# A change to a kernel

A Trainium2 kernel in raw Bass. Each change is traced through the code before it is run; then its result is given, and at the end why.

## The inputs

The reference program's inputs, by name, type and shape:

~~~text
x: float32 [3125, 32]
src: int32 [50000]
dst: int32 [50000]
edge_attr_32: float32 [50000, 32]
edge_attr_4: float32 [50000, 4]
edge_weight1: float32 [50000, 1]
L0_gnn_W1: float32 [32, 64]
L0_gnn_b1: float32 [64]
L0_gnn_W2: float32 [64, 256]
L0_gnn_b2: float32 [256]
L0_gnn_si_w0: float32 [8, 8]
L0_gnn_si_w1: float32 [8, 8]
L1_gnn_Wl: float32 [3, 32, 256]
L1_gnn_bl: float32 [3, 256]
L1_gnn_Wr: float32 [3, 32, 256]
L1_gnn_br: float32 [3, 256]
L1_gnn_att: float32 [3, 8, 32]
L1_gnn_conv_bias: float32 [3, 32]
L1_gnn_bn_gamma: float32 [3, 32]
L1_gnn_bn_beta: float32 [3, 32]
~~~

## The kernel

This version passes the check below. Parts that the changes do not touch are left out, as marked.

~~~python
import concourse.bass as bass
from concourse import mybir
from contextlib import ExitStack
F32 = mybir.dt.float32
BF16 = mybir.dt.bfloat16
I32 = mybir.dt.int32
ALU = mybir.AluOpType
ACT = mybir.ActivationFunctionType
AX = mybir.AxisListType
P = 128
N, E, C = 3125, 50000, 32
NB = 25
NP = NB * P
REAL = N - (NB - 1) * P
CH = 16
J = 25
T = CH * J
EP = T * P
CE = J * P
H, HC = 8, 256
ROW = C + H
VW = HC + 2 * H
MW = C + 1
ST = 4
NS = T // ST
ITEMS = NS + NB - 1
# ... lines 27 to 32 stand in the diff
C110 = 3.0 ** -0.5
SI = 8.0 ** -0.5
GATHER = 16
class Chain:
    def __init__(self, eng, sem):
        self.eng, self.sem, self.n, self.base = eng, sem, 0, None
    def value(self):
        return self.n if self.base is None else self.base + self.n
    def mark(self, ins):
        ins.then_inc(self.sem, 1)
        self.n += 1
        return self.value()
    def link(self, ins):
        self.mark(ins)
        self.eng.wait_ge(self.sem, self.value())
    def enter(self, i, start, per):
        self.out, self.per = self.n, per
        self.base, self.n = i * per + (self.out - start * per), 0
    def leave(self, rounds):
        assert self.n == self.per, (self.n, self.per)
        self.n, self.base = self.out + self.per * rounds, None
def build(nc, A, out):
    ctx = ExitStack()
    with ctx, nc.allow_non_contiguous_dma(reason="small vectors and list transposes"):
        def sb(name, shape, dt=F32):
            return ctx.enter_context(nc.sbuf_tensor(name, shape, dt))
        def dram(name, shape, dt=F32):
            return nc.dram_tensor(name, shape, dt, kind="Internal").ap()
# ... lines 61 to 66 stand in the diff
        pens_d = dram("pens_d", (P, 2))
        carry_d = dram("carry_d", (H, 2, CH))
        walk_d = dram("walk_d", (2, P))
        ident = sb("ident", [P, P])
        ones = sb("ones", [P, P])
        iota_f = sb("iota_f", [P, P])
        iota_i = sb("iota_i", [P, P], I32)
        part_f = sb("part_f", [P, 1])
# ... lines 75 to 77 left out
        srcf, dstf = src_all[:, 0:T], dst_all[:, 0:T]
# ... lines 79 to 82 left out
        walk_t = sb("walk_t", [1, P], I32)
        walk_b = sb("walk_b", [1, P], I32)
        base128 = sb("base128", [P, P])
# ... lines 86 to 91 left out
        xsr = sb("xsr", [P, T, MW])
        pm = sb("pm", [P, T, 2 * H])
        ring = sb("ring", [P, 2, CH, 2 * ROW])
        gate = sb("gate", [P, 2])
        stage = sb("stage", [P, 2, 2 * CH], I32)
        work = sb("work", [P, 8192 + CE])
        logit = work[:, 8192:8192 + CE]
        slotV = work[:, 0:2 * ST * VW].rearrange("p (s t w) -> p s t w", s=2, t=ST)
        slotO = work[:, 2 * ST * VW:2 * ST * (VW + P)].rearrange("p (s t w) -> p s t w", s=2, t=ST)
# ... lines 101 to 103 left out
        drel = sb("drel", [P, 2, ST])
        small = sb("small", [P, 1024])
# ... lines 106 to 108 left out
        wz = sb("wz", [C + 1, HC + 2 * H])
        attb = sb("attb", [P, HC])
        attc = sb("attc", [P, 2])
        attp = sb("attp", [P, 2, P])
        bz = sb("bz", [P, 4])
        wlr = sb("wlr", [P, 2, C])
        vecs = sb("vecs", [P, 4, HC])
        w1_sb = sb("w1_sb", [C, MLP])
        b1_sb = sb("b1_sb", [MLP, 1])
# ... lines 118 to 123 stand in the diff
        RE = work[:, 2048:4096].rearrange("p (s h e) -> p s h e", s=2, h=2)
        LIN = work[:, 4096:4352].rearrange("p (s e) -> p s e", s=2)
        XP = work[:, 4352:6400].rearrange("p (s q g r) -> p s q g r", s=2, q=4, g=4)
        EA = work[:, 0:1024].rearrange("p (s c k) -> p s c k", s=2, k=C)
        EAT = work[0:C, 1024:2048].rearrange("p (s e) -> p s e", s=2)
        H1T = work[0:MLP + 1, 2048:3072].rearrange("p (s e) -> p s e", s=2)
        COEF = work[:, 3072:3840].rearrange("p (c r i) -> p c r i", c=CH, r=6)
        PROD = work[:, 3840:5376].rearrange("p (s t r) -> p s t r", s=2, t=2)
# ... lines 132 to 136 left out
        class Phase:
# ... lines 138 to 141 left out
            def sem(self, name):
                self.sems.append(nc.alloc_semaphore(name=f"{name}_{names[0]}"))
                return self.sems[-1]
            def block(self):
                return self.ctx.enter_context(nc.Block())
# ... lines 147 to 152 left out
        with Phase() as ph:
            s_x, s_pads, s_pool, s_dma, s_c = (ph.sem(n) for n in ("x_in", "pads_set", "pool_step", "pad_copies", "dve_step"))
# ... lines 155 to 158 left out
            def _(e):
                ch = Chain(e, s_pool)
                ch.link(e.memset(ident[:, :], 0.0))
                ch.link(e.affine_select(out=ident[:, :], in_=ident[:, :], compare_op=ALU.not_equal, fill=1.0,
                                        base=0, pattern=[[-1, P]], channel_multiplier=1))
                ch.link(e.memset(nodemask[:, :], 1.0))
                ch.link(e.affine_select(out=nodemask[:, NB - 1:NB], in_=nodemask[:, NB - 1:NB], compare_op=ALU.is_gt,
                                        fill=0.0, base=REAL, pattern=[[0, 1]], channel_multiplier=-1))
                ch.link(e.iota(iota_i[:, :], pattern=[[1, P]], base=0, channel_multiplier=0))
                ch.link(e.tensor_copy(iota_f[:, :], iota_i[:, :]))
                ch.link(e.iota(iota_i[:, 0:1], pattern=[[0, 1]], base=0, channel_multiplier=1))
                ch.link(e.tensor_copy(part_f[:, :], iota_i[:, 0:1]))
            @block.vector
            def _(e):
                ch = Chain(e, s_c)
                v = nc.vector
                v.memset(padi, PAD_NODE).then_inc(s_pads, 1)
                v.memset(minus, -1).then_inc(s_pads, 1)
                v.memset(work[:, 0:C], 0.0).then_inc(s_pads, 1)
                v.memset(ones[:, :], 1.0)
                v.memset(src_all[:, T:], 0.0)
# ... lines 180 to 186 stand in the diff
            def _(e):
                e.wait_ge(s_pads, 5)
                e.wait_ge(s_c, 1)
                n = 0
                pads = EP + 1 - E
                e.dma_start(dst_pad[0:1].rearrange("(a n) -> a n", a=1), minus).then_inc(s_dma, 16)
                e.dma_start(dst_pad[1:E + 1], A["dst"]).then_inc(s_dma, 16)
                e.dma_start(src_pad[0:E], A["src"]).then_inc(s_dma, 16)
                n = 3
                for o in range(0, pads, 1024):
                    w = min(1024, pads - o)
                    e.dma_start(dst_pad[1 + E + o:1 + E + o + w].rearrange("(a n) -> a n", a=1), padi[:, 0:w]).then_inc(s_dma, 16)
                    w = min(1024, EP - E - o)
# ... lines 200 to 208 stand in the diff
                e.dma_start(b1_sb[:, :], A["L0_gnn_b1"].rearrange("(p a) -> p a", a=1)).then_inc(s_dma, 16)
# ... lines 210 to 216 stand in the diff
                e.wait_ge(s_dma, 16 * n)
            @block.scalar
            def _(e):
                e.wait_ge(s_pads, 3)
                k = 0
# ... lines 222 to 229 stand in the diff
            s_conv = ph.sem("lists_float")
            block = ph.block()
            rows = [logit[0:TR, k * 512:(k + 1) * 512] for k in range(3)]
            rowsf = [logit[0:TR, (3 + k) * 512:(4 + k) * 512] if k < 3 else None for k in range(3)]
            rep = work[:, 0:CE + 2].bitcast(I32)
            repf = work[:, CE + 2:2 * CE + 4]
            lastd = small[:, 0:NS].bitcast(I32)
            key = small[:, 128:128 + NS]
            cmpk = small[:, 256:256 + NS]
            tk = small[:, 384:388]
            @block.sync
            def _(e):
# ... lines 242 to 247 stand in the diff
                e.dma_start(walk_d.rearrange("a p -> p a"), tk[:, 0:2]).then_inc(s_w, 16)
                e.dma_start(pens_d, small[:, 400:402]).then_inc(s_w, 16)
                e.wait_ge(s_w, 33)
                e.dma_start(small[0:1, 512:512 + P], walk_d[0:1, :]).then_inc(s_w, 16)
                e.dma_start(small[0:1, 640:640 + P], walk_d[1:2, :]).then_inc(s_w, 16)
                e.dma_start(base128[:, :], row_bcast(walk_d[1, :])).then_inc(s_w, 16)
                for k in range(2):
                    e.dma_start(pens[:, k, :], pens_d[:, k].rearrange("(c h) -> h c", h=H)).then_inc(s_w, 16)
                e.wait_ge(s_w, 33 + 80)
            @block.vector
            def _(e):
                v = nc.vector
                ch = Chain(e, s_c)
                e.wait_ge(s_in, 64)
                for k in range(3):
                    ch.link(v.tensor_copy(rowsf[k], rows[k].bitcast(I32)))
                v.memset(small[:, 1000:1001], 0.0).then_inc(s_conv, 1)
                ch.link(v.tensor_scalar(lastd, lastd, 7, None, ALU.arith_shift_right))
                ch.link(v.tensor_copy(key, lastd))
                ch.link(v.tensor_tensor(key, key, iota_f[:, 0:NS], ALU.add))
                ch.link(v.tensor_scalar(cmpk, key, part_f[:, 0:1], None, ALU.is_lt))
# ... lines 269 to 275 stand in the diff
                ch.link(v.tensor_tensor(work[:, 0:CE], repf[:, 1:CE + 1], repf[:, 2:CE + 2], ALU.not_equal))
                ch.link(v.tensor_scalar(end_pen[:, :], work[:, 0:CE], -BIG, None, ALU.mult))
                ch.link(v.tensor_reduce(small[:, 400:401], start_pen[:, :], AX.X, ALU.min))
                ch.link(v.tensor_reduce(small[:, 401:402], end_pen[:, :], AX.X, ALU.min))
                v.memset(small[:, 1001:1002], 0.0).then_inc(s_w, 1)
                e.wait_ge(s_t, 3)
                for k, o in enumerate((srcf, dstf, lastf)):
# ... lines 283 to 291 left out
            def _(e):
                e.wait_ge(s_conv, 1)
                for k in range(3):
                    for b in range(4):
                        last = nc.tensor.transpose(psf[:, k * 512 + b * TR:k * 512 + (b + 1) * TR],
                                                   rowsf[k][:, b * P:(b + 1) * P], ident[0:TR, 0:TR])
                    last.then_inc(s_t, 1)
        def layer_norm_relu(src, dst):
            with Phase() as ph:
                s_c, s_q = ph.sem("dve_step"), ph.sem("root")
# ... lines 302 to 320 left out
                def _(e):
                    e.wait_ge(s_c, 6)
                    nc.scalar.activation(var, var, ACT.Sqrt).then_inc(s_q, 1)
        def turn_features():
            with Phase() as ph:
                s_t = ph.sem("turned")
                s_e = ph.sem("copied")
# ... lines 328 to 330 left out
                def _(e):
                    nc.vector.memset(featT[C:C + 1, :], 1.0)
                @block.tensor
                def _(e):
                    for g, w in groups:
                        for b in range(w):
                            last = nc.tensor.transpose(ps[0:C, g // 4, b * P:(b + 1) * P], feat[:, g + b, :], ident[:, :])
                        last.then_inc(s_t, 1)
                @block.scalar
                def _(e):
                    for g, w in groups:
                        e.wait_ge(s_t, g // 4 + 1)
                        nc.scalar.activation(featT[0:C, g * P:(g + w) * P], ps[0:C, g // 4, 0:w * P], ACT.Copy).then_inc(s_e, 1)
        def write_tables(both):
            with Phase() as ph:
                s_o = ph.sem("tables_out")
                block = ph.block()
                @block.sync
                def _(e):
                    e.dma_start(table_src.rearrange("(b p) c -> p b c", p=P), tabs[:, :, :]).then_inc(s_o, 16)
                    if both:
                        e.dma_start(table_dst.rearrange("(b p) c -> p b c", p=P), tabd[:, :, :]).then_inc(s_o, 16)
                    e.wait_ge(s_o, 32 if both else 16)
# ... lines 354 to 357 left out
        def gather_program(e, s_ready, s_gath, s_gate, both):
            def window(par, need):
                e.wait_ge(s_ready[par], need)
                e.tensor_tensor(gate[:, par:par + 1], ones[:, 0:1], ones[:, 0:1], ALU.add).then_inc(s_gate, 1)
                for c in range(CH):
                    for k, tab in ((0, table_src), (1, table_dst))[:2 if both else 1]:
                        e.indirect_dma_start(
                            out=ring[:, par, c, k * ROW:(k + 1) * ROW], out_offset=None, in_=tab[:, :],
                            in_offset=bass.IndirectOffsetOnAxis(ap=stage[:, par, k * CH + c:k * CH + c + 1], axis=0),
# ... lines 367 to 384 left out
        def first(x):
            return isinstance(x, int)
        def wait(e, sem, x):
            if not (isinstance(x, int) and x <= 0):
                e.wait_ge(sem, x)
        layer_norm_relu(xres, feat)
        with Phase() as ph:
            s_c = ph.sem("dve_step")
            block = ph.block()
            @block.vector
            def _(e):
                ch = Chain(e, s_c)
                ch.link(nc.vector.memset(tabs[:, :, :], 0.0))
                ch.link(nc.vector.tensor_copy(tabs[:, :, 0:C], feat[:, :, :]))
                ch.link(nc.vector.memset(work[:, 2048:3072], 1.0))
                for par in range(2):
                    nc.vector.tensor_copy(stage[:, par, 0:CH], src_jc[:, par, :])
        write_tables(False)
        GW = CH * GATHER
        with Phase() as ph:
            s_ready = [ph.sem("staged0"), ph.sem("staged1")]
            s_gath = [ph.sem("gathered0"), ph.sem("gathered1")]
            s_gate = ph.sem("gate_passed")
# ... lines 408 to 412 left out
            def _(e):
                gather_program(e, s_ready, s_gath, s_gate, False)
            @block.sync
            def _(e):
                ea_v = ea32_pad.rearrange("(c j p) k -> j p c k", c=CH, p=P)
                def window(j, par, i):
                    wait(e, s_t, 4 * j - 4 if not first(j) or j >= 2 else 0)
                    e.dma_start(EA[:, par, :, :], ea32_rows(j)).then_inc(s_ea[par], 16)
                def ea32_rows(j):
                    if first(j):
                        return ea_v[j]
                    return ea_v[bass.ds(j, 1)].rearrange("a p c k -> (a p) c k")
                pairs(e, window)
            @block.tensor
            def _(e):
                def turn(j, par, i, g):
# ... lines 429 to 431 left out
                    for k in range(4):
                        last = nc.tensor.transpose(ps[0:C, g % 2, k * P:(k + 1) * P], EA[:, par, 4 * g + k, :], ident[:, :])
# ... lines 434 to 438 left out
                def weights(j, g):
                    e.wait_ge(s_hr, 4 * j + g + 1)
                    wait(e, s_pr, 8 * j + 2 * g - 2)
                    for k in range(4):
                        last = nc.tensor.matmul(ps[:, 4 + 2 * (g % 2) + k // 2, (k % 2) * HC:(k % 2 + 1) * HC],
# ... lines 444 to 455 left out
            def _(e):
                def window(j, par, i):
                    for g in range(4):
                        e.wait_ge(s_t, 4 * j + g + 1)
                        wait(e, s_h, 4 * j + g - 1)
                        nc.scalar.activation(EAT[:, g % 2, :], ps[0:C, g % 2, :], ACT.Copy).then_inc(s_tc, 1)
                        e.wait_ge(s_h, 4 * j + g + 1)
                        wait(e, s_w, 8 * j + 2 * g - 2)
                        nc.scalar.activation(H1T[0:MLP, g % 2, :], ps[0:MLP, 2 + g % 2, :], ACT.Relu,
                                             bias=b1_sb[:, :]).then_inc(s_hr, 1)
                pairs(e, window)
            @block.vector
            def _(e):
                v = nc.vector
                ch = Chain(e, s_c)
                v.memset(small[:, 0:1], 0.0).then_inc(s_ready[0], 1)
                v.memset(small[:, 1:2], 0.0).then_inc(s_ready[1], 1)
                per = 2 * (14 + 8 * 3)
                def window(j, par, i):
                    at = bass.ds(j, 1) if not first(j) else slice(j, j + 1)
# ... lines 476 to 489 left out
                    if not (first(j) and j + 2 >= J):
                        e.wait_ge(s_gate, j + 1)
                        v.tensor_copy(stage[:, par, 0:CH], src_next[:, at, :].rearrange("p a c -> p (a c)")).then_inc(s_ready[par], 1)
                    for u in range(8):
# ... lines 494 to 504 left out
                        last = v.tensor_tensor(pr[:, :, 320:384].rearrange("p t (k o) -> p t k o", o=MUL),
                                               W[:, :, 192:256].rearrange("p t (k o) -> p t k o", o=MUL),
                                               cf[:, :, 40:48, None].to_broadcast([P, 2, MUL, MUL]), ALU.mult)
                        last.then_inc(s_pr, 1)
                        e.wait_ge(s_pr, 8 * j + u + 1)
                        v.tensor_reduce(RED[:, 2 * u:2 * u + 2, :, :].rearrange("p t r o -> p (t r) o"),
                                        pr.rearrange("p t (r i o) -> p (t r) o i", i=MUL, o=MUL), AX.X, ALU.add).then_inc(s_red, 1)
                    e.wait_ge(s_red, 8 * j + 8)
                    msg = xsr[:, :, :].rearrange("p (c j) k -> p j c k", j=J)[:, at, :, :].rearrange("p a c k -> p (a c) k")
                    ch.mark(v.tensor_tensor(msg[:, :, 0:MUL], RED[:, :, 0, :], RED[:, :, 5, :], ALU.add))
                    mv = msg[:, :, MUL:C].rearrange("p c (o m) -> p c o m", m=3)
                    for m in range(3):
                        ch.link(v.tensor_tensor(TMP[:, :, :, m], RED[:, :, 1, :], sh[:, :, 1 + m:2 + m].to_broadcast([P, CH, MUL]), ALU.mult))
                    for m in range(3):
                        ch.link(v.tensor_tensor(mv[:, :, :, m], TMP[:, :, :, m], RED[:, :, 2 + m, :], ALU.add))
# ... lines 520 to 561 stand in the diff
                                                    start=(t == 0), stop=(t == ST - 1))
                        last.then_inc(s_mm, 1)
                    item(0, 0)
                    item(1, 1)
                    with e.Fori(1, ITEMS // 2) as i:
# ... lines 567 to 573 stand in the diff
            s_m, s_c = ph.sem("self"), ph.sem("dve_step")
            s_w = ph.sem("scaled")
            block = ph.block()
            @block.vector
            def _(e):
                v = nc.vector
                ch = Chain(e, s_c)
                v.tensor_scalar(siw[:, :], siw[:, :], SI, None, ALU.mult).then_inc(s_w, 1)
                ch.link(v.tensor_copy(count[:, :], acc[:, :, C]))
                ch.link(v.tensor_tensor(xres[:, :, :], xres[:, :, :], acc[:, :, 0:C], ALU.add))
                e.wait_ge(s_m, 1)
                ch.link(v.tensor_tensor(xres[:, 0:16, :], xres[:, 0:16, :], ps[:, 0, :].rearrange("p (b c) -> p b c", c=C), ALU.add))
                ch.link(v.tensor_tensor(xres[:, 16:NB, :], xres[:, 16:NB, :],
                                        ps[:, 1, 0:(NB - 16) * C].rearrange("p (b c) -> p b c", c=C), ALU.add))
            @block.tensor
            def _(e):
                e.wait_ge(s_w, 1)
                for b in range(NB):
                    last = nc.tensor.matmul(psf[:, b * C:(b + 1) * C], featT[0:C, b * P:(b + 1) * P], siw[:, :], start=True, stop=True)
                last.then_inc(s_m, 1)
        layer_norm_relu(xres, feat)
        for l in range(L):
# ... lines 596 to 599 left out
            with Phase() as ph:
                s_in, s_c = ph.sem("weights_in"), ph.sem("dve_step")
                block = ph.block()
                @block.sync
                def _(e):
                    n = 0
                    for k, w in enumerate((Wl, Wr, Wl, Wr)):
                        e.dma_start(wst[k * C:(k + 1) * C, :], w).then_inc(s_in, 16)
                    for dst_t, w, b in ((wl_aug, Wl, bl), (wr_aug, Wr, br)):
                        e.dma_start(dst_t[0:C, :], w).then_inc(s_in, 16)
                        e.dma_start(dst_t[C:C + 1, :], b.rearrange("(a n) -> a n", a=1)).then_inc(s_in, 16)
                    e.dma_start(attb[:, :], row_bcast(att)).then_inc(s_in, 16)
                    e.dma_start(attc[:, :], att.rearrange("(k p) -> p k", p=P)).then_inc(s_in, 16)
                    e.dma_start(bz[:, 0:2], bl.rearrange("(k p) -> p k", p=P)).then_inc(s_in, 16)
                    e.dma_start(bz[:, 2:4], br.rearrange("(k p) -> p k", p=P)).then_inc(s_in, 16)
                    for h in range(H):
                        e.dma_start(wlr[(h % 4) * C:(h % 4 + 1) * C, h // 4, :], Wl[:, h * C:(h + 1) * C]).then_inc(s_in, 16)
                    e.dma_start(vecs[:, 0, :], row_bcast(bl)).then_inc(s_in, 16)
                    for k, name in enumerate(("conv_bias", "bn_gamma", "bn_beta")):
                        e.dma_start(vecs[:, 1 + k, 0:C], row_bcast(A["L1_gnn_" + name][l])).then_inc(s_in, 16)
                    e.wait_ge(s_in, 16 * 24)
                @block.vector
                def _(e):
# ... lines 623 to 625 left out
                    e.wait_ge(s_in, 16 * 24)
# ... lines 627 to 640 left out
            with Phase() as ph:
                s_z, s_r, s_l, s_c, s_p = (ph.sem(n) for n in ("self_z", "self_relu", "self_logit", "dve_step", "self_prod"))
# ... lines 643 to 645 left out
                def _(e):
                    for b in range(NB):
                        wait(e, s_l, b - 1)
                        nc.tensor.matmul(ps[:, b % 2, 0:HC + 2 * H], featT[:, b * P:(b + 1) * P], wz[:, :], start=True, stop=True).then_inc(s_z, 1)
                @block.scalar
                def _(e):
                    for b in range(NB):
                        e.wait_ge(s_z, b + 1)
                        wait(e, s_l, b - 1)
                        nc.scalar.activation(rz[:, b % 2, :], ps[:, b % 2, 0:HC], ACT.Relu).then_inc(s_r, 1)
# ... lines 656 to 677 left out
            with Phase() as ph:
                s_ready = [ph.sem("staged0"), ph.sem("staged1")]
                s_gath = [ph.sem("gathered0"), ph.sem("gathered1")]
                s_gate = ph.sem("gate_passed")
# ... lines 682 to 685 left out
                def _(e):
                    gather_program(e, s_ready, s_gath, s_gate, True)
# ... lines 688 to 727 left out
                def _(e):
                    def window(j, par, i):
                        at = bass.ds(j, 1) if not first(j) else slice(j, j + 1)
# ... lines 731 to 741 left out
                        col = bass.ds(j * P, P) if not first(j) else slice(j * P, j * P + P)
# ... lines 743 to 745 left out
                def _(e):
# ... lines 747 to 749 left out
                    def window(j, par, i):
# ... lines 751 to 760 left out
                        if not (first(j) and j + 2 >= J):
                            e.wait_ge(s_gate, j + 1)
                            at = bass.ds(j, 1) if not first(j) else slice(j, j + 1)
# ... lines 764 to 767 left out
                            v.tensor_copy(stage[:, par, CH:], dst_next[:, at, :].rearrange("p a c -> p (a c)")).then_inc(s_ready[par], 1)
                    pairs(e, window)
            with Phase() as ph:
                s_c, s_d, s_e, s_t, s_o = (ph.sem(n) for n in ("dve_step", "carries", "exp", "turned", "copied"))
                block = ph.block()
                ends = small[:, 0:2]
# ... lines 774 to 778 left out
                def _(e):
# ... lines 780 to 786 left out
                    e.wait_ge(s_d, 48)
                    ch.mark(v.tensor_tensor_scan(cc[:, 0, 1:CH + 1], pens[:, 0, :], eh[:, 0, :], -BIG, ALU.add, ALU.max))
                    ch.link(v.tensor_tensor_scan(cc[:, 1, 0:CH][:, ::-1], pens[:, 1, ::-1], eh[:, 1, ::-1], -BIG, ALU.add, ALU.max))
                    e.wait_ge(s_d, 112)
# ... lines 791 to 794 left out
                    for j in range(J):
# ... lines 796 to 799 left out
                        v.tensor_tensor(pmv[:, :, H:], ps[:, j % 2, P:2 * P].rearrange("p (c h) -> p c h", h=H), lj, ALU.mult).then_inc(s_o, 1)
                @block.sync
                def _(e):
                    e.wait_ge(s_c, 5)
                    e.dma_start(ends_d, ends).then_inc(s_d, 16)
                    e.wait_ge(s_d, 16)
                    for k in range(2):
                        e.dma_start(eh[:, k, :], ends_d[:, k].rearrange("(c h) -> h c", h=H)).then_inc(s_d, 16)
                    e.wait_ge(s_c, 7)
                    e.dma_start(carry_d[:, 0, :], cc[:, 0, 0:CH]).then_inc(s_d, 16)
                    e.dma_start(carry_d[:, 1, :], cc[:, 1, 1:CH + 1]).then_inc(s_d, 16)
                    e.wait_ge(s_d, 80)
                    for k in range(2):
                        e.dma_start(carry[:, k:k + 1], carry_d[:, k, :].rearrange("h c -> c h")).then_inc(s_d, 16)
                @block.scalar
                def _(e):
                    e.wait_ge(s_c, 11)
                    nc.scalar.activation(logit[:, :], logit[:, :], ACT.Exp).then_inc(s_e, 1)
                @block.tensor
                def _(e):
                    e.wait_ge(s_e, 1)
                    for j in range(J):
                        wait(e, s_o, j - 1)
                        nc.tensor.transpose(ps[:, j % 2, 0:P], logit[:, j * P:(j + 1) * P], ident[:, :])
# ... lines 824 to 830 stand in the diff
            with Phase() as ph:
                s_c, s_x = ph.sem("dve_step"), ph.sem("exps")
                block = ph.block()
                NH = NB * H
                m1 = small[:, 0:NH].rearrange("p (b h) -> p b h", h=H)
                m2 = small[:, NH:2 * NH].rearrange("p (b h) -> p b h", h=H)
                w12 = small[:, 0:2 * NH]
                mx = small[:, 2 * NH:3 * NH].rearrange("p (b h) -> p b h", h=H)
                cb = small[:, 3 * NH:3 * NH + NB]
                @block.vector
                def _(e):
# ... lines 842 to 848 left out
                    e.wait_ge(s_x, 1)
# ... lines 850 to 863 left out
                def _(e):
                    e.wait_ge(s_c, 5)
                    nc.scalar.activation(w12, w12, ACT.Exp).then_inc(s_x, 1)
            with Phase() as ph:
                s_t, s_a, s_m, s_o = (ph.sem(n) for n in ("turned", "turned_copied", "heads", "conv"))
                block = ph.block()
                G = 5
                AT = work[:, 0:2 * G * P].rearrange("p (b k n) -> p b k n", b=G, k=2)
                @block.tensor
                def _(e):
                    for g in range(NB // G):
                        wait(e, s_a, g)
                        for b in range(G):
                            for k in range(2):
                                last = nc.tensor.transpose(psf[:, (2 * b + k) * P:(2 * b + k + 1) * P], acc[:, g * G + b, k * P:(k + 1) * P], ident[:, :])
                        last.then_inc(s_t, 1)
                        e.wait_ge(s_a, g + 1)
                        wait(e, s_o, g - 1)
                        for b in range(G):
                            for k in range(2):
                                last = nc.tensor.matmul(ps[:, 4 + g % 2, b * C:(b + 1) * C], AT[:, b, k, :], wlr[:, k, :], start=(k == 0), stop=(k == 1))
                        last.then_inc(s_m, 1)
                @block.scalar
                def _(e):
                    for g in range(NB // G):
                        e.wait_ge(s_t, g + 1)
                        wait(e, s_m, g)
                        nc.scalar.activation(AT[:, :, :, :].rearrange("p b k n -> p (b k n)"), psf[:, 0:2 * G * P], ACT.Copy).then_inc(s_a, 1)
                @block.vector
                def _(e):
                    for g in range(NB // G):
                        e.wait_ge(s_m, g + 1)
                        nc.vector.tensor_tensor(conv[:, g * G:(g + 1) * G, :], ps[:, 4 + g % 2, 0:G * C].rearrange("p (b c) -> p b c", c=C),
                                                vecs[:, 1, None, 0:C].to_broadcast([P, G, C]), ALU.add).then_inc(s_o, 1)
            with Phase() as ph:
                s_c, s_m, s_q = (ph.sem(n) for n in ("dve_step", "node_sums", "root"))
# ... lines 900 to 929 left out
                base = 4 if l < L - 1 else 3
                @block.tensor
                def _(e):
                    e.wait_ge(s_c, base)
                    nc.tensor.matmul(ps[:, 0, 0:C], ones[:, :], part, start=True, stop=True).then_inc(s_m, 1)
                    e.wait_ge(s_c, base + 5)
                    nc.tensor.matmul(ps[:, 1, 0:C], ones[:, :], part, start=True, stop=True).then_inc(s_m, 1)
                @block.scalar
                def _(e):
                    e.wait_ge(s_c, base + 6)
                    nc.scalar.activation(rstd, var, ACT.Sqrt).then_inc(s_q, 1)
# ... lines 941 to 944 left out
            def _(e):
                e.dma_start(out[0:(NB - 1) * P, :].rearrange("(b p) c -> p b c", p=P), xres[:, 0:NB - 1, :]).then_inc(s_o, 16)
                e.dma_start(out[(NB - 1) * P:N, :], xres[0:REAL, NB - 1, :]).then_inc(s_o, 16)
                e.wait_ge(s_o, 32)
# ... lines 949 to 964 left out
~~~

## The check

Each version is built for the chip and then run in the instruction-level simulator with its race detector on. The run must end, and the outputs must be finite and agree with the reference within bounds. A version can fail by a data race, a semaphore race, a deadlock, NaN or inf, wrong values, a read of memory that it has not written, or a refusal by the build. The simulator fills memory that was never written with NaN and refuses most reads of bytes that still belong to an earlier tile.

## Change 1, to the kernel above

~~~diff
--- before.py
+++ after.py
@@ -27,6 +27,7 @@
 PAD_NODE = NP - 1
 BIG = 1e30
 EPS = 1e-5
+EROW = 40
 L = 3
 MUL, MLP = 8, 64
 ALPHA = 0.25
@@ -61,6 +62,8 @@
         dst_pad = dram("dst_pad", (EP + 2,), I32)
         src_pad = dram("src_pad", (EP,), I32)
         ea32_pad = dram("ea32_pad", (EP, C))
+        ea4_pad = dram("ea4_pad", (EP, 4))
+        edge_rows = dram("edge_rows", (EP, EROW))
         table_src = dram("table_src", (NP, ROW))
         table_dst = dram("table_dst", (NP, ROW))
         ends_d = dram("ends_d", (P, 2))
@@ -118,6 +121,7 @@
         w2_sb = sb("w2_sb", [MLP + 1, HC])
         siw = sb("siw", [C, C])
         ea4 = sb("ea4", [P, T, 4])
+        unsorted = sb("unsorted", [1, 1], I32)
         ps = ctx.enter_context(nc.psum_tensor("ps", [P, 8, 512], F32))
         psf = ps[:, :, :].rearrange("p a b -> p (a b)")
         XT = work[:, 0:2048].rearrange("p (s q e) -> p s q e", s=2, e=P)
@@ -180,7 +184,7 @@
                 v.memset(dst_all[:, T:], 0.0)
                 v.memset(xsr[:, :, :], 0.0)
                 v.memset(ring[:, :, :, :], 0.0)
-                v.memset(ea4[:, :, :], 0.0).then_inc(s_pads, 1)
+                v.memset(gate[:, :], 0.0).then_inc(s_pads, 1)
                 ch.link(v.memset(xres[:, :, :], 0.0))
                 v.memset(siw[:, :], 0.0).then_inc(s_pads, 1)
             @block.sync
@@ -200,9 +204,7 @@
                     e.dma_start(src_pad[E + o:E + o + w].rearrange("(a n) -> a n", a=1), padi[:, 0:w]).then_inc(s_dma, 16)
                     n += 2
                 e.dma_start(ea32_pad[0:E, :], A["edge_attr_32"]).then_inc(s_dma, 16)
-                full = E // P
-                e.dma_start(ea4[:, 0:full, :], A["edge_attr_4"][0:full * P, :].rearrange("(t p) k -> p t k", p=P)).then_inc(s_dma, 16)
-                e.dma_start(ea4[0:E - full * P, full, :], A["edge_attr_4"][full * P:E, :]).then_inc(s_dma, 16)
+                e.dma_start(ea4_pad[0:E, :], A["edge_attr_4"]).then_inc(s_dma, 16)
                 e.dma_start(xres[:, 0:NB - 1, :], A["x"][0:(NB - 1) * P, :].rearrange("(b p) c -> p b c", p=P)).then_inc(s_dma, 16)
                 e.dma_start(xres[0:REAL, NB - 1, :], A["x"][(NB - 1) * P:N, :]).then_inc(s_dma, 16)
                 e.dma_start(w1_sb[:, :], A["L0_gnn_W1"]).then_inc(s_dma, 16)
@@ -210,7 +212,7 @@
                 e.dma_start(w2_sb[0:MLP, :], A["L0_gnn_W2"]).then_inc(s_dma, 16)
                 e.dma_start(w2_sb[MLP:MLP + 1, :], A["L0_gnn_b2"].rearrange("(a n) -> a n", a=1)).then_inc(s_dma, 16)
                 e.dma_start(siw[0:MUL, 0:MUL], A["L0_gnn_si_w0"]).then_inc(s_dma, 16)
-                n += 10
+                n += 9
                 for m in range(3):
                     e.dma_start(siw[MUL + m:C:3, MUL + m:C:3], A["L0_gnn_si_w1"]).then_inc(s_dma, 16)
                     n += 1
@@ -222,8 +224,128 @@
                 for o in range(E, EP, P):
                     w = min(P, EP - o)
                     e.dma_start(ea32_pad[o:o + w, :], work[0:w, 0:C]).then_inc(s_x, 16)
-                    k += 1
+                    e.dma_start(ea4_pad[o:o + w, :], work[0:w, 0:4]).then_inc(s_x, 16)
+                    k += 2
                 e.wait_ge(s_x, 16 * k)
+        with Phase() as ph:
+            s_in, s_c, s_m = ph.sem("lists_in"), ph.sem("dve_step"), ph.sem("counted")
+            block = ph.block()
+            here, after = (work[:, k * T:(k + 1) * T].bitcast(I32) for k in range(2))
+            @block.sync
+            def _(e):
+                for k, a in enumerate((here, after)):
+                    e.dma_start(a, dst_pad[1 + k:1 + k + EP].rearrange("(p n) -> p n", n=T)).then_inc(s_in, 16)
+            @block.vector
+            def _(e):
+                v = nc.vector
+                ch = Chain(e, s_c)
+                e.wait_ge(s_in, 32)
+                ch.link(v.tensor_tensor(work[:, 2 * T:3 * T], here, after, ALU.is_gt))
+                ch.link(v.tensor_reduce(small[:, 0:1], work[:, 2 * T:3 * T], AX.X, ALU.add))
+                e.wait_ge(s_m, 1)
+                ch.link(v.tensor_scalar(unsorted[:, :], ps[0:1, 0, 0:1], 0.0, None, ALU.is_gt))
+            @block.tensor
+            def _(e):
+                e.wait_ge(s_c, 2)
+                nc.tensor.matmul(ps[:, 0, 0:1], ones[:, :], small[:, 0:1], start=True, stop=True).then_inc(s_m, 1)
+        with Phase() as ph:
+            s_k, s_st, s_th, s_cc, s_cmp, s_row, s_idx, s_gate, s_put, s_back, s_set, s_i = (ph.sem(n) for n in (
+                "chunk_in", "tile_dst_in", "threshold_step", "chunk_step", "compared", "row_in", "rank_staged", "gate_passed",
+                "row_put", "list_back", "sort_set", "iotas"))
+            s_kc = ph.sem("keys")
+            block = ph.block()
+            key_i = work[:, 0:CE].bitcast(I32)
+            key, less, place = (work[:, k * CE:(k + 1) * CE] for k in (0, 1, 2))
+            pmf = pm[:, :, :].rearrange("p t k -> p (t k)")
+            d4, inner, chunk_of, thr, t1, cnt, rank, dcol = (pmf[:, k * T:(k + 1) * T] for k in range(8))
+            row = small[:, 0:EROW]
+            rank_i = small[:, 64:65].bitcast(I32)
+            chunk_at = small[:, 66:67]
+            KEY = 4096.0
+            @block.gpsimd
+            def _(e):
+                flag = e.value_load(unsorted[0:1, 0:1], min_val=0, max_val=1)
+                with e.If(flag > 0):
+                    e.iota(work[:, CE:CE + T].bitcast(I32), pattern=[[0, CH], [P, J]], base=0, channel_multiplier=1).then_inc(s_i, 1)
+                    e.iota(work[:, CE + T:CE + 2 * T].bitcast(I32), pattern=[[1, CH], [0, J]], base=0, channel_multiplier=0).then_inc(s_i, 1)
+                    e.iota(place.bitcast(I32), pattern=[[1, CE]], base=0, channel_multiplier=0).then_inc(s_i, 1)
+                    with e.Fori(0, T) as t:
+                        e.wait_ge(s_idx, t + 1)
+                        e.tensor_tensor(gate[:, 0:1], ones[:, 0:1], ones[:, 0:1], ALU.add).then_inc(s_gate, 1)
+                        e.indirect_dma_start(out=edge_rows[:, :], out_offset=bass.IndirectOffsetOnAxis(ap=rank_i, axis=0),
+                                             in_=row, in_offset=None).then_inc(s_put, 16)
+            @block.vector
+            def _(e):
+                v = nc.vector
+                flag = e.value_load(unsorted[0:1, 0:1], min_val=0, max_val=1)
+                with e.If(flag > 0):
+                    ch = Chain(e, s_th)
+                    e.wait_ge(s_i, 3)
+                    ch.link(v.tensor_copy(inner, work[:, CE:CE + T].bitcast(I32)))
+                    ch.link(v.tensor_copy(chunk_of, work[:, CE + T:CE + 2 * T].bitcast(I32)))
+                    ch.link(v.tensor_copy(place, place.bitcast(I32)))
+                    ch.link(v.memset(rank, 0.0))
+                    ch.link(v.memset(row, 0.0))
+                    ch.link(v.memset(chunk_at, 0.0))
+                    e.wait_ge(s_st, 16)
+                    ch.link(v.tensor_scalar(d4, dcol.bitcast(I32), KEY, None, ALU.mult))
+                    with e.Fori(0, CH) as c:
+                        ch.enter(c, 0, 9)
+                        e.wait_ge(s_k, 16 * c + 16)
+                        ch.link(v.tensor_scalar(key, key_i, KEY, None, ALU.mult))
+                        ch.link(v.tensor_tensor(key, key, place, ALU.add))
+                        ch.link(v.tensor_scalar(t1, chunk_of, chunk_at, KEY - 1, ALU.is_gt, ALU.mult))
+                        ch.link(v.tensor_tensor(thr, d4, t1, ALU.add))
+                        ch.link(v.scalar_tensor_tensor(t1, chunk_of, chunk_at, inner, ALU.is_equal, ALU.mult))
+                        ch.link(v.tensor_tensor(thr, thr, t1, ALU.add))
+                        ch.mark(v.memset(small[:, 67:68], 0.0))
+                        with e.Fori(0, T) as t:
+                            v.tensor_scalar(less, key, thr[:, bass.ds(t, 1)], None, ALU.is_lt).then_inc(s_cmp, 1)
+                            e.wait_ge(s_cmp, c * (2 * T) + 2 * t + 1)
+                            v.tensor_reduce(cnt[:, bass.ds(t, 1)], less, AX.X, ALU.add).then_inc(s_cmp, 1)
+                            e.wait_ge(s_cmp, c * (2 * T) + 2 * t + 2)
+                        ch.link(v.tensor_tensor(rank, rank, cnt, ALU.add))
+                        ch.link(v.tensor_scalar(chunk_at, chunk_at, 1.0, None, ALU.add))
+                        ch.leave(CH)
+                    e.wait_ge(s_row, 64)
+                    v.tensor_copy(rank_i, rank[:, 0:1]).then_inc(s_idx, 1)
+                    with e.Fori(1, T) as t:
+                        e.wait_ge(s_gate, t)
+                        e.wait_ge(s_row, 64 * t + 64)
+                        v.tensor_copy(rank_i, rank[:, bass.ds(t, 1)]).then_inc(s_idx, 1)
+            @block.sync
+            def _(e):
+                flag = e.value_load(unsorted[0:1, 0:1], min_val=0, max_val=1)
+                with e.If(flag > 0):
+                    e.dma_start(dcol.bitcast(I32), dst_pad[1:EP + 1].rearrange("(t p) -> p t", p=P)).then_inc(s_st, 16)
+                    e.wait_ge(s_st, 16)
+                    chunks = dst_pad[1:EP + 1].rearrange("(c n) -> c n", n=CE)
+                    with e.Fori(0, CH) as c:
+                        e.wait_ge(s_th, c * 9 + 7)
+                        e.dma_start(key_i, chunks[bass.ds(c, 1), :].rearrange("a n -> (a n)").partition_broadcast(P)).then_inc(s_k, 16)
+                    tiles = dst_pad[1:EP + 1].rearrange("(t p a) -> t p a", p=P, a=1)
+                    srcs = src_pad.rearrange("(t p a) -> t p a", p=P, a=1)
+                    e.wait_ge(s_th, 7 + 9 * CH)
+                    attr4, attr32 = ea4_pad.rearrange("(t p) k -> t p k", p=P), ea32_pad.rearrange("(t p) k -> t p k", p=P)
+                    def load_row(t):
+                        for lo, hi, a in ((0, 1, tiles), (1, 2, srcs), (2, 6, attr4), (6, 6 + C, attr32)):
+                            to = row[:, lo:hi].bitcast(I32) if hi <= 2 else row[:, lo:hi]
+                            at = bass.ds(t, 1) if not isinstance(t, int) else slice(t, t + 1)
+                            e.dma_start(to, a[at].rearrange("t p a -> (t p) a")).then_inc(s_row, 16)
+                    load_row(0)
+                    with e.Fori(1, T) as t:
+                        e.wait_ge(s_put, 16 * t)
+                        load_row(t)
+                    e.wait_ge(s_put, 16 * T)
+                    rows_i = edge_rows.bitcast(I32)
+                    n = 0
+                    for o in range(0, EP, CE):
+                        e.dma_start(dst_pad[1 + o:1 + o + CE].rearrange("(n a) -> n a", a=1), rows_i[o:o + CE, 0:1]).then_inc(s_back, 16)
+                        e.dma_start(src_pad[o:o + CE].rearrange("(n a) -> n a", a=1), rows_i[o:o + CE, 1:2]).then_inc(s_back, 16)
+                        e.dma_start(ea4_pad[o:o + CE, :], edge_rows[o:o + CE, 2:6]).then_inc(s_back, 16)
+                        e.dma_start(ea32_pad[o:o + CE, :], edge_rows[o:o + CE, 6:6 + C]).then_inc(s_back, 16)
+                        n += 4
+                    e.wait_ge(s_back, 16 * n)
         TR = T // 4
         with Phase() as ph:
             s_in, s_t, s_c, s_w, s_rep = (ph.sem(n) for n in ("lists_in", "lists_turned", "dve_step", "walk_out", "dst_in"))
@@ -242,6 +364,7 @@
                 for k, a in enumerate((src_pad[0:EP], dst_pad[1:EP + 1], dst_pad[2:EP + 2])):
                     e.dma_start(rows[k].bitcast(I32), a.rearrange("(p n) -> p n", n=512)).then_inc(s_in, 16)
                 e.dma_start(lastd, row_bcast(dst_pad[1:EP + 1].rearrange("(s n) -> s n", n=ST * P)[:, ST * P - 1]),).then_inc(s_in, 16)
+                e.dma_start(ea4[:, :, :], ea4_pad.rearrange("(t p) k -> p t k", p=P)).then_inc(s_rep, 16)
                 for c in range(CH):
                     e.dma_start(rep[c * H:(c + 1) * H, :], row_bcast(dst_pad[c * CE:(c + 1) * CE + 2], H)).then_inc(s_rep, 16)
                 e.wait_ge(s_w, 1)
@@ -269,7 +392,7 @@
                 ch.link(v.tensor_reduce(tk[:, 2:3], cmpk, AX.X, ALU.add))
                 ch.link(v.tensor_scalar(tk[:, 0:1], tk[:, 2:3], float(ST), None, ALU.mult))
                 ch.link(v.tensor_tensor(tk[:, 1:2], part_f[:, 0:1], tk[:, 2:3], ALU.subtract))
-                e.wait_ge(s_rep, 16 * CH)
+                e.wait_ge(s_rep, 16 * CH + 16)
                 ch.link(v.tensor_copy(repf, rep))
                 ch.link(v.tensor_tensor(work[:, 0:CE], repf[:, 1:CE + 1], repf[:, 0:CE], ALU.not_equal))
                 ch.link(v.tensor_scalar(start_pen[:, :], work[:, 0:CE], -BIG, None, ALU.mult))
@@ -520,42 +643,56 @@
                 pairs(e, window, [(ch, 2 * 18)])
         def segment_sums(width, edge_values):
             with Phase() as ph:
-                s_v, s_mm, s_acc, s_c, s_d = (ph.sem(n) for n in ("values", "sums", "added", "zeroed", "relative"))
+                s_v, s_o, s_mm, s_acc, s_d = (ph.sem(n) for n in ("values", "selected", "sums", "added", "relative"))
                 block = ph.block()
                 @block.vector
                 def _(e):
                     v = nc.vector
                     v.memset(acc[:, :, :], 0.0).then_inc(s_acc, 1)
-                    def make(k, slot):
-                        at = first(k) and slice(k, k + 1) or bass.ds(k, 1)
-                        t4 = e.value_load(walk_t[0:1, at], min_val=0, max_val=T - ST)
-                        v.tensor_tensor(drel[:, slot, :], dstf[:, bass.ds(t4, ST)], base128[:, at].to_broadcast([P, ST]),
+                    def col(k):
+                        return slice(k, k + 1) if first(k) else bass.ds(k, 1)
+                    def tile_of(k):
+                        return e.value_load(walk_t[0:1, col(k)], min_val=0, max_val=T - ST)
+                    def block_of(k):
+                        return e.value_load(walk_b[0:1, col(k)], min_val=0, max_val=NB - 1)
+                    def make(k, slot, t4):
+                        wait(e, s_mm, k - 1)
+                        v.tensor_tensor(drel[:, slot, :], dstf[:, bass.ds(t4, ST)], base128[:, col(k)].to_broadcast([P, ST]),
                                         ALU.subtract).then_inc(s_d, 1)
-                        wait(e, s_mm, k - 1)
-                        n = edge_values(v, slot, t4)
-                        e.wait_ge(s_d, k + 1)
-                        v.tensor_tensor(slotO[:, slot, :, :], iota_f[:, None, :].to_broadcast([P, ST, P]),
-                                        drel[:, slot, :, None].to_broadcast([P, ST, P]), ALU.is_equal).then_inc(s_v, 1)
-                    def add(k, slot):
-                        at = first(k) and slice(k, k + 1) or bass.ds(k, 1)
-                        b = e.value_load(walk_b[0:1, at], min_val=0, max_val=NB - 1)
+                        edge_values(v, slot, t4).then_inc(s_v, 1)
+                    def add(k, slot, b):
                         e.wait_ge(s_mm, k + 1)
                         e.wait_ge(s_acc, k + 1)
                         row = acc[:, bass.ds(b, 1), 0:width].rearrange("p a w -> p (a w)")
                         v.tensor_tensor(row, row, ps[:, slot, 0:width], ALU.add).then_inc(s_acc, 1)
-                    make(0, 0)
-                    make(1, 1)
-                    add(0, 0)
+                    def round_of(k, before):
+                        t4 = [tile_of(k + u) for u in range(4)]
+                        b = [block_of(k + u - 1) for u in range(0 if before else 1, 4)]
+                        for u in range(4):
+                            make(k + u, u % 2, t4[u])
+                            if u or before:
+                                add(k + u - 1, (u - 1) % 2, b.pop(0))
+                    round_of(0, False)
+                    with e.Fori(1, ITEMS // 4) as i:
+                        round_of(4 * i, True)
+                    add(ITEMS - 1, 1, block_of(ITEMS - 1))
+                @block.gpsimd
+                def _(e):
+                    def select(k, slot):
+                        wait(e, s_mm, k - 1)
+                        e.wait_ge(s_d, k + 1)
+                        e.tensor_tensor(slotO[:, slot, :, :], iota_f[:, None, :].to_broadcast([P, ST, P]),
+                                        drel[:, slot, :, None].to_broadcast([P, ST, P]), ALU.is_equal).then_inc(s_o, 1)
+                    select(0, 0)
+                    select(1, 1)
                     with e.Fori(1, ITEMS // 2) as i:
-                        make(2 * i, 0)
-                        add(2 * i - 1, 1)
-                        make(2 * i + 1, 1)
-                        add(2 * i, 0)
-                    add(ITEMS - 1, 1)
+                        select(2 * i, 0)
+                        select(2 * i + 1, 1)
                 @block.tensor
                 def _(e):
                     def item(k, slot):
                         e.wait_ge(s_v, k + 1)
+                        e.wait_ge(s_o, k + 1)
                         wait(e, s_acc, k if not (first(k) and k < 2) else 0)
                         for t in range(ST):
                             last = nc.tensor.matmul(ps[:, slot, 0:width], slotO[:, slot, t, :], slotV[:, slot, t, 0:width],
@@ -567,7 +704,7 @@
                         item(2 * i, 0)
                         item(2 * i + 1, 1)
         def message_values(v, slot, t4):
-            v.tensor_copy(slotV[:, slot, :, 0:MW], xsr[:, bass.ds(t4, ST), :])
+            return v.tensor_copy(slotV[:, slot, :, 0:MW], xsr[:, bass.ds(t4, ST), :])
         segment_sums(MW, message_values)
         turn_features()
         with Phase() as ph:
@@ -824,7 +961,7 @@
                         nc.tensor.transpose(ps[:, j % 2, P:2 * P], SCAN_F[:, j * P:(j + 1) * P], ident[:, :]).then_inc(s_t, 1)
             def attention_values(v, slot, t4):
                 v.tensor_copy(slotV[:, slot, :, HC:], pm[:, bass.ds(t4, ST), :])
-                v.tensor_tensor(slotV[:, slot, :, 0:HC].rearrange("p t (h c) -> p t h c", c=C),
+                return v.tensor_tensor(slotV[:, slot, :, 0:HC].rearrange("p t (h c) -> p t h c", c=C),
                                 pm[:, bass.ds(t4, ST), 0:H, None].to_broadcast([P, ST, H, C]),
                                 xsr[:, bass.ds(t4, ST), None, 0:C].to_broadcast([P, ST, H, C]), ALU.mult)
             segment_sums(VW, attention_values)
~~~

### Trace

1. Hunks, in order.
 - `EROW = 40` and DRAM `ea4_pad` (51200×4) and `edge_rows` (51200×40) are added.
 - `unsorted` [1,1] int32 is added in SBUF, a negligible growth.
 - The `ea4` memset becomes a `gate` memset; two `ea4` loads become one copy into `ea4_pad`; `n += 10` becomes 9.
 - The scalar queue also zeroes the tail of `ea4_pad`.
 - A new phase counts descents of dst into `unsorted` (`work`, `small`, PSUM bank 0).
 - A new phase sorts the edge list under `If(flag > 0)` (`work`, `pm`, `small`, 13 semaphores).
 - `ea4` is loaded in the list phase on `s_rep`, whose wait rises by 16.
 - `segment_sums` moves `slotO` to gpsimd with `s_o`; vector runs rounds of four items. Both value functions return their last instruction.

2. Setup counts. `s_pads` still gets five increments: padi, minus, work, gate, siw; sync waits 5. The old ten DMAs were ea32, two ea4, two xres, w1, b1, two w2, siw. One is gone, so `n += 9` is exact. For the tail, `range(50000, 51200, 128)` gives 10 trips, the last with w = 48; `k += 2` makes 20 DMAs and a wait of 320. The source `work[0:w, 0:4]` lies in the zeroed `work[:, 0:C]`, and `wait_ge(s_pads, 3)` covers it. The two queues write disjoint rows. All rows 0..51199 of `ea4_pad` are written.

3. Does dropping the `ea4` memset leave NaN? The later load is `ea4_pad.rearrange("(t p) k -> p t k", p=P)` over all 400 tiles and fills every element. It shares `s_rep` with CH = 16 broadcasts; vector waits 272, exactly 17 DMAs, so no partial count is relied on. It has 51200 runs over 16 engines, 3200 each, far under 65,535.

4. Counting phase. `here` = `dst_pad[1:51201]`, `after` = `dst_pad[2:51202]`. dst_pad has 51202 entries; pads = 1201 fill 50001..51201. Both lie in bounds and are written. Vector waits 32, compares into `work[:, 800:1200]`, and reduces to `small[:, 0:1]`, linked as s_c 1 and 2. PE waits 2 and multiplies `ones` by the sums with `start=True`; vector waits `s_m` 1 and reads one PSUM tensor on partition 0 into `unsorted`. PSUM accesses are ordered both ways. The ones matrix was written in the preceding phase. The final link waits for the write, and three engines load the flag only in the next phase's block.

5. Which branch runs? The walk is built from the last dst of each group (`lastd`), which needs dst in order, and the version before passed without a sort. A sorted list gives count 0 and flag 0; the padding 3199 exceeds every real node 3124, so no descent occurs at the end. The branch must still build, and be right if taken.

6. Sort, operands. `work` has 11392 columns; key, less and place end at 9600. `pm` flattened has 6400; eight lists of 400 end at 3200. `d4` is at most 3199·4096 = 13,103,104; plus 4095 it stays below 2^24, so the fp32 ALU is exact. For a later chunk thr = d4+4095 counts all equal dst; for the same chunk d4+inner; for an earlier one d4. Ranks are therefore unique and stable, which matters because the Trainium skill's DMA engines page says repeated scatter rows keep only one writer. Who writes `inner` and `chunk_of`? The iota pattern over 16×25 gives 128j+p and c, and vector waits `s_i` 3 before copying.

7. Sort, semaphores. Links before the loop: three copies, three memsets, d4 = 7. Per chunk: six links, one mark, two links = 9, so `leave` holds. Sync waits `c * 9 + 7`: 7 at c = 0, 16 at c = 1 after all reads of the first chunk, 142 at c = 15. Vector waits 16c+16 on `s_k`. Could the key load for chunk 0 hit live bytes? It writes columns 0..3199; the iota scratch starts at 3200. `less` overwrites that scratch only after the linked copies. The inner loop uses s_cmp 800c+2t+1 and +2, last 12800, with each write and reduce waited. No gap appears.

8. Scatter trips. Sync loads row 0 after s_th = 151, four DMAs, s_row 64. Vector waits 64, writes `rank_i`, s_idx 1; gpsimd scatters, s_put 16. For t = 1, sync waits s_put 16 and reloads `row`; vector waits s_gate 1 and s_row 128, which transitively means the scatter has finished reading `rank_i`. At t = 399 the wait is 25600. After s_put 6400 sync copies 64 DMAs back and waits 1024. No cycle: the order is row, rank, scatter, row. `row` is memset whole, so columns 38 and 39 are written. `edge_rows` is fully covered by 51200 distinct ranks before any read.

9. `segment_sums`, trips. T = 400, NS = 100, ITEMS = 124; 124/4 = 31 rounds, the last covering 120..123, then `add(123)` in slot 1. Round 0 makes 0..3 and adds 0..2, with `b` holding three entries. In round i ≥ 1 the first add is 4i−1 in slot `(0-1) % 2` = 1, which is odd and correct. Gpsimd and PE cover 0,1 and 2i, 2i+1 to 123, the same total.

10. Is `drel` overwritten while gpsimd reads it? `make(2)` waits `s_mm` 1; PE raised that after `e.wait_ge(s_o, k + 1)` with k = 0, so select(0) had finished. A middle trip, k = 62, waits 61, implying select(60) done. Slot `slotO` is likewise guarded by gpsimd's own `wait(e, s_mm, k - 1)`. `select` waits s_d k+1 for the new `drel`, so it reads neither stale nor unwritten bytes. These suspicions close.

11. Does `s_v` cover both attention writes, now that the third instruction is gone? The increment rides on the last vector instruction, the multiply, while the `pm` copy precedes it. The Trainium skill's PSUM page calls the VectorE queue strict FIFO; the multiply comes right behind the copy and writes other columns of the slot. The increment is on an engine instruction, not a nop. The earlier version likewise signalled once after several writes. This is accepted, though FIFO queueing is the only printed support.

12. PSUM and deadlock. PE item k waits s_acc k; add(k−2) leaves exactly k, so the bank is read before reuse. Vector at make(k) waits s_mm k−1, already met by add(k−2). Gpsimd needs `s_mm` k−1, the same wait as make(k), and s_d, raised before the values. So 0,1 start, then each add frees the next: no cycle. Gpsimd touches only SBUF, which the PSUM rules require. `ALU.is_equal` on its tensor_tensor is ordinary elementwise work; its cost is time only, by the shared port lock.

13. More value loads per round (up to eight live on vector) raise register use. The allocator is not printed, so no fault can be rested on it. The dynamic scalar column `thr[:, bass.ds(t, 1)]` is a [P,1] pointer operand; nothing printed refuses it.

14. Weighing: no certain fault appears. The riskiest new access is gpsimd's read of `drel` against vector's rewrite, closed by `wait(e, s_mm, k - 1)` with PE's `e.wait_ge(s_o, k + 1)`. The remaining doubt is a build refusal over registers or the conditional loops. The forecast is that it passes.

Verdict before the run: it passes the check (chance of passing: 77 in 100).

### Result

The version was refused by the build.

~~~text
AssertionError: tensor_tensor on nc.gpsimd: is_equal with in0 dt.float32, in1 dt.float32 and out dt.float32 has no Pool-engine datapath: with a floating-point out the Pool engine runs only pow, or add, subtract and mult on floating-point inputs (neuron-cc: NCC_IBIR766 "the Pool engine only supports pow/add/subtract/mult for float TensorTensor", or NCC_IXCG966 / NCC_IXCG083 when in0 is a 32- or 64-bit integer); use nc.vector.tensor_tensor
  line 708, in build: segment_sums(MW, message_values)
  line 679, in segment_sums: @block.gpsimd
  line 686, in _: select(0, 0)
  line 684, in select: e.tensor_tensor(slotO[:, slot, :, :], iota_f[:, None, :].to_broadcast([P, ST, P]),
~~~

## Trying a fix

The message refuses a `tensor_tensor` on `nc.gpsimd` with `is_equal`, both inputs and the output float32: with a floating-point output the Pool engine runs only pow, add, subtract and mult in that form. The change moved the `slotO` comparison from `v.tensor_tensor` into `select`, and `select(0, 0)`, reached from `segment_sums(MW, message_values)`, is the first call. The other printed Pool `tensor_tensor` calls, on `gate`, add. The repair must supply the same 0/1 tile from a form the message does not refuse. Within one `t`, `drel` is one value per partition, so `tensor_scalar` over `iota_f` with that pointer gives the row. This keeps the work on gpsimd, where a move back to vector would undo it. Four instructions make an item, each with its own increment on `s_o`, so the tensor engine's count must become `ST * k + ST`.

~~~diff
--- before.py
+++ after.py
@@ -682,6 +682,6 @@
                         wait(e, s_mm, k - 1)
                         e.wait_ge(s_d, k + 1)
-                        e.tensor_tensor(slotO[:, slot, :, :], iota_f[:, None, :].to_broadcast([P, ST, P]),
-                                        drel[:, slot, :, None].to_broadcast([P, ST, P]), ALU.is_equal).then_inc(s_o, 1)
+                        for t in range(ST):
+                            e.tensor_scalar(slotO[:, slot, t, :], iota_f[:, :], drel[:, slot, t:t + 1], None, ALU.is_equal).then_inc(s_o, 1)
                     select(0, 0)
                     select(1, 1)
@@ -693,5 +693,5 @@
                     def item(k, slot):
                         e.wait_ge(s_v, k + 1)
-                        e.wait_ge(s_o, k + 1)
+                        e.wait_ge(s_o, ST * k + ST)
                         wait(e, s_acc, k if not (first(k) and k < 2) else 0)
                         for t in range(ST):
~~~

No float `tensor_tensor` comparison remains on gpsimd. Item 0 waits for 4 on `s_o`, item 123 for 496, equal to 124 items of four increments, so `drel` and `slotO` are reused only after all four selections finish. The main risk is that Pool refuses `is_equal` in `tensor_scalar` too; the message limits itself to `tensor_tensor`. The later attention phase and the simulator run have not been reached and may hide another fault. Chance of passing: 68 in 100.

The patched version passed the check.

The run confirms that the build accepts `tensor_scalar` with `is_equal` on gpsimd here and that the check passes with four `s_o` increments per item; it was not run on a chip. The patch cures the fault: the refused operation is gone and the selection stays on gpsimd. It adds no wait; it gives up the single instruction per item. The sort branch should not run on ordered input, so this run proves little about it.

## Why change 1 failed

The deciding rule comes from the build's message: a Pool `tensor_tensor` accepts few operations when its output is floating-point, and a comparison is not one of them. Before the change the same comparison was issued by `v.tensor_tensor`, on the Vector engine, where this Pool rule does not apply.

On a chip. The build refuses this version, so no program exists and nothing reaches a chip.

The trace in hindsight. Step 12 went wrong. It wrote "`ALU.is_equal` on its tensor_tensor is ordinary elementwise work; its cost is time only". It checked that gpsimd touches only SBUF, and took the operation itself as legal without checking which operations Pool accepts for float32. The printed code shows the facts to which the rule applies: `def sb(name, shape, dt=F32)`, `iota_f`, `drel` and `work` allocated with no dtype, and `ALU.is_equal` under `@block.gpsimd`. The rule itself appears in the message.

Step 13 left register use open. The patched version keeps every value load of the rounds and passed, so registers were not a fault. Step 14 inherits the error of step 12: it found no certain fault and placed the remaining doubt on registers and conditional loops, while the refusal came from the Pool comparison.

To carry over. When a change moves an instruction to another engine, check the instruction form, ALU operation and dtypes together against what that engine executes, not only the memory it can reach; on Pool, a `tensor_tensor` with floating-point inputs and output is refused unless its operation is pow, add, subtract or mult.
